# A change to a kernel

A Trainium2 kernel in raw Bass. Each change is traced through the code before it is run; then its result is given, and at the end why.

## The inputs

The reference program's inputs, by name, type and shape:

~~~text
x: float32 [64, 2048, 24, 12]
L0_conv_pe_w: float32 [2048, 768]
L0_conv_pe_b: float32 [768]
L0_conv_ln_g: float32 [768]
L0_conv_ln_b: float32 [768]
L0_conv_in_w: float32 [768, 3072]
L0_conv_conv_w: float32 [1536, 1, 3]
L0_conv_conv_b: float32 [1536]
L0_conv_A_log: float32 [1536, 16]
L0_conv_xproj_w: float32 [1536, 80]
L0_conv_dtproj_w: float32 [48, 1536]
L0_conv_dtproj_b: float32 [1536]
L0_conv_D_param: float32 [1536]
L0_conv_out_w: float32 [1536, 2048]
L1_conv_pe_w: float32 [2048, 768]
L1_conv_pe_b: float32 [768]
L1_conv_ln_g: float32 [768]
L1_conv_ln_b: float32 [768]
L1_conv_in_w: float32 [768, 3072]
L1_conv_conv_w: float32 [1536, 1, 3]
L1_conv_conv_b: float32 [1536]
L1_conv_A_log: float32 [1536, 16]
L1_conv_xproj_w: float32 [1536, 80]
L1_conv_dtproj_w: float32 [48, 1536]
L1_conv_dtproj_b: float32 [1536]
L1_conv_D_param: float32 [1536]
L1_conv_out_w: float32 [1536, 2048]
L2_conv_pe_w: float32 [2048, 768]
L2_conv_pe_b: float32 [768]
L2_conv_ln_g: float32 [768]
L2_conv_ln_b: float32 [768]
L2_conv_in_w: float32 [768, 3072]
L2_conv_conv_w: float32 [1536, 1, 3]
L2_conv_conv_b: float32 [1536]
L2_conv_A_log: float32 [1536, 16]
L2_conv_xproj_w: float32 [1536, 80]
L2_conv_dtproj_w: float32 [48, 1536]
L2_conv_dtproj_b: float32 [1536]
L2_conv_D_param: float32 [1536]
L2_conv_out_w: float32 [1536, 2048]
L3_conv_pe_W: float32 [2048, 768]
L3_conv_pe_b: float32 [768]
L3_conv_ln_g: float32 [768]
L3_conv_ln_b: float32 [768]
L3_conv_in_W: float32 [768, 3072]
L3_conv_conv_w: float32 [1536, 1, 3]
L3_conv_conv_b: float32 [1536]
L3_conv_xproj_W: float32 [1536, 80]
L3_conv_dt_W: float32 [48, 1536]
L3_conv_dt_b: float32 [1536]
L3_conv_A_log: float32 [1536, 16]
L3_conv_D_param: float32 [1536]
L3_conv_out_W: float32 [1536, 2048]
~~~

## The kernel

This version passes the check below. Parts that the changes do not touch are left out, as marked.

~~~python
from contextlib import ExitStack
import numpy as np
import concourse.bass as bass
from concourse import mybir
ALU = mybir.AluOpType
ACT = mybir.ActivationFunctionType
AX = mybir.AxisListType
F32 = mybir.dt.float32
P = 128
LAYERS = 4
B, C, H, W = 64, 2048, 24, 12
PIX = H * W
G3 = 3
T = G3 * G3
HID, INNER, STATE, RANK = 768, 1536, 16, 48
EPS = 1e-5
GN_GROUPS = 32
CJ = C // P
KH = HID // P
KI = INNER // P
DBC = RANK + 2 * STATE
HALVES = 2
HB = B // HALVES
TOK = HB * T
QB = 4
QG = B // QB
HG = HB // QB
CHUNKS = 4
JC = CJ // CHUNKS
CHUNK = JC * TOK
# ... lines 31 to 37 stand in the diff
WT = 12
XW = KI // 3
PEW = KH * CJ // WT
NZ = 4
MT = 4
XB = QB
FREE = 1
V_PEB, V_G, V_B = 0, KH, 2 * KH
V_CW = 3 * KH
V_CB = V_CW + 3 * KI
V_DTB = V_CB + KI
V_D = V_DTB + KI
V_A = V_D + KI
NV = V_A + KI * STATE
C_ID, C_BLK, C_ONE = 0, P, 2 * P
C_RS, C_PS, C_LE, C_EN, C_IE = (3 * P + T * n for n in range(5))
NC = 3 * P + 5 * T
def interpolation(n_out):
    src = np.clip((np.arange(n_out) + 0.5) * (G3 / n_out) - 0.5, 0.0, G3 - 1.0)
# ... lines 57 to 65 left out
def constants():
# ... lines 67 to 71 left out
    py = np.kron(np.eye(G3), np.ones((1, H // G3))) / (H // G3)
    px = np.kron(np.eye(G3), np.ones((1, W // G3))) / (W // G3)
    ly = np.array([(py @ ry @ u[k]) @ u[k] / n1[k] for k in range(G3)])
    lx = np.array([(px @ rx @ u[k]) @ u[k] / n1[k] for k in range(G3)])
    e = np.sqrt(np.outer(gy, gx)).ravel()
    lam = np.outer(ly, lx).ravel()
    n = np.outer(n1, n1).ravel()
    con = np.zeros((P, NC), np.float32)
    con[:, C_ID:C_ID + P] = np.eye(P)
    lanes = P // GN_GROUPS
    con[:, C_BLK:C_BLK + P] = np.kron(np.eye(GN_GROUPS), np.ones((lanes, lanes)))
    con[:, C_ONE:C_ONE + P] = 1.0 / HID
    en = 0.5 * e / n
    con[:, C_RS:C_RS + T] = 1 / (e * en)
    con[:, C_PS:C_PS + T] = e / (lam * n * (PIX // T)) / en
    con[:, C_LE:C_LE + T] = lam / e * en
    con[:, C_EN:C_EN + T] = en ** 2
    con[:, C_IE:C_IE + T] = en / e
    rmat = np.kron(ry, rx).T
    spread = np.zeros((P, PIX), np.float32)
    for i in range(QB):
        spread[32 * i:32 * i + T] = rmat
# ... lines 94 to 100 stand in the diff
STATE_STEP = [BACK_STEP[c * JC + JC - 1] + COPY_LAG for c in range(CHUNKS)]
CHUNK_STEP = [n + 2 for n in STATE_STEP]
SUM_STEP = [n + 1 for n in CHUNK_STEP]
GN_STEP = SUM_STEP[-1] + 1
VEC_STEP = GN_STEP
PE_STEP = [GN_STEP + n for n in (2, 3, 4, 6, 7, 8)]
LN_STEP = PE_STEP[-1] + 1
# ... lines 108 to 118 stand in the diff
    def __init__(self, back, here, front):
        self.steps = []
        for n in range(STEPS):
            todo = []
            if here:
                todo += [("z", m) for m in on(n, Z_STEP)]
            if back:
                todo += [("out", j) for j in on(n, BACK_STEP)]
            if here:
                todo += [("dt", m) for m in on(n, DT_STEP) if m >= MT]
            if front:
                todo += [("pe", m) for m in on(n, PE_STEP)]
                todo += [("in", i) for i in on(n, IN_STEP)]
                todo += [("xp", i) for i in range(KI // XW) if n == XP_STEP]
                todo += [("dt", m) for m in on(n, DT_STEP) if m < MT]
            self.steps.append(todo)
        every = [e for todo in self.steps for e in todo]
        self.product = {e: i for i, e in enumerate(e for e in every if e[0] != "xp")}
        self.chunks, self.at = [], []
        for n, todo in enumerate(self.steps):
            for kind, i in todo:
# ... lines 140 to 143 left out
                elif kind in ("out", "xp"):
                    self.chunks.append((kind, i, (kind, i)))
                    self.at.append(n)
                elif kind in ("in", "z") and i % 2 == 0:
                    self.chunks.append((kind, i, (kind, i + 1)))
                    self.at.append(n)
        assert not front or [e[0] for e in self.chunks[-WR:]] == ["xp"] * WR
        self.chunk = {(kind, i): n for n, (kind, i, _) in enumerate(self.chunks)}
# ... lines 152 to 154 left out
assert ROUND[0] % MB == 0 and ROUND[1] % WR == 0
class Order:
    def __init__(self, eng, sem):
        self.eng, self.sem, self.base, self.k = eng, sem, 0, 0
    def done(self, ins):
        ins.then_inc(self.sem, 1)
        self.k += 1
    def wait(self):
        self.eng.wait_ge(self.sem, self.base + self.k)
    def link(self, ins):
        self.done(ins)
        self.wait()
    def loop(self, start, end, per):
        return _OrderLoop(self, start, end, per)
class _OrderLoop:
# ... lines 170 to 178 left out
    def __exit__(self, *e):
        o = self.o
        if e[0] is None:
            assert o.k == self.per, (o.k, self.per)
        self.fori.__exit__(*e)
        o.base, o.k = self.base, self.k + (self.end - self.start) * self.per
def functionals(dve, o, S, M, ct, out, tmp, freed=None):
    a0, a1, a2, d0, d1, d2, m01, m23, a01, aw, dw, mdiff, msum = tmp
    for g, (a, d) in enumerate(((a0, d0), (a1, d1), (a2, d2))):
# ... lines 188 to 192 left out
    ins = dve.tensor_tensor(a01, a0, a1, ALU.add)
# ... lines 194 to 197 left out
    o.done(dve.scalar_tensor_tensor(aw, a1, 0.25, a0, ALU.mult, ALU.add))
    o.done(dve.tensor_tensor(out[3], d0, d1, ALU.add))
    o.done(dve.scalar_tensor_tensor(dw, d1, 0.75, d0, ALU.mult, ALU.add))
# ... lines 201 to 206 left out
    o.done(dve.scalar_tensor_tensor(out[4], a2, -2.0, a01, ALU.mult, ALU.add))
    o.done(dve.scalar_tensor_tensor(a0, a2, -1.25, aw, ALU.mult, ALU.add))
    o.done(dve.scalar_tensor_tensor(d0, d2, 0.25, dw, ALU.mult, ALU.add))
    o.wait()
    o.done(dve.scalar_tensor_tensor(out[2], mdiff, 3 * ct, a0, ALU.mult, ALU.add))
    o.done(dve.scalar_tensor_tensor(out[1], msum, -ct, d0, ALU.mult, ALU.add))
    o.wait()
FUNCTIONALS = 20
def to_points(dve, o, src, dst):
    o.done(dve.tensor_tensor(dst(0), src(0), src(2), ALU.add))
    o.done(dve.scalar_tensor_tensor(dst(1), src(2), -2.0, src(0), ALU.mult, ALU.add))
    o.wait()
    o.link(dve.tensor_tensor(dst(2), dst(0), src(1), ALU.subtract))
    o.link(dve.tensor_tensor(dst(0), dst(0), src(1), ALU.add))
def to_modes(dve, o, src, dst, ready=None):
# ... lines 222 to 224 left out
    o.link(dve.scalar_tensor_tensor(dst(2), src(1), -2.0, dst(0), ALU.mult, ALU.add))
# ... lines 226 to 228 left out
    else:
        o.link(last)
# ... lines 231 to 236 left out
def statistics(nc, sb, ps, sem, x, con_d, pr_d, s_d, cperp):
# ... lines 238 to 273 left out
    with nc.Block() as block:
# ... lines 275 to 318 left out
        def _(act):
# ... lines 320 to 322 left out
            def images(g, k):
                for i in range(QB):
                    act.wait_ge(x_full[i], (g + 1) * 16)
                    for n in range(2):
                        act.wait_ge(x_squared, FREE + (g * QB + i) * 2 + n)
                        act.activation(junk[:, 0:half], xb[:, i, n * half:(n + 1) * half], ACT.Square,
                                       accum_out=sumsq[:, bass.ds(g * QB + i, 1), n:n + 1]).then_inc(x_squared, 1)
                    act.wait_ge(x_squared, FREE + (g * QB + i + 1) * 2)
                    if i == 0:
                        act.wait_ge(ysum_free, FREE + g)
                    act.wait_ge(x_summed, g * QB + i + 1)
                    act.activation(ysum[:, k, i, :].rearrange("p (c n) -> p c n", c=CHUNKS), sums[:, i % 2, :, 0:JC * 6 * W],
                                   ACT.Copy).then_inc(ysum_full, 1)
            scales = energy_scales()
            def square(g):
                act.wait_ge(staged, g + 1)
                for k, scale in enumerate(scales):
                    ins = act.activation(sq_r[:].rearrange("p (j b k) -> p j b k", b=QB, k=T)[:, :, :, k], stage[:, 0, :, :, k],
                                         ACT.Square, scale=scale)
                ins.then_inc(r_squared, 1)
            images(0, 0)
            with act.Fori(0, QG // 2 - 1) as n:
                for k in range(2):
                    images(n * 2 + k + 1, 1 - k)
                    square(n * 2 + k)
            images(QG - 1, 1)
# ... lines 349 to 351 left out
        def _(dve):
# ... lines 353 to 355 left out
            def image(g, i):
# ... lines 357 to 363 left out
                o.done(dve.scalar_tensor_tensor(ymom[:, i, :], row_b[:, 0, :], 3.0, row_b[:, 1, :], ALU.mult, ALU.add))
# ... lines 365 to 372 left out
            def group(g, k, following):
# ... lines 374 to 389 left out
                st = stage[:].rearrange("p a j b (y x) -> p a b j y x", x=G3)
# ... lines 391 to 394 left out
                for kx in range(G3):
                    fx = (0, 3, 4)[kx]
                    dve.tensor_tensor(st[:, 0, :, :, :, kx], z[:, kx, :, :, 0:3], spread(rs[:, :, kx], 3), ALU.mult)
                    dve.tensor_tensor(st[:, 1, :, :, 0, kx], z[:, fx, :, :, 0],
                                      pscale[:, 0:1, kx].unsqueeze(1).broadcast_to([P, QB, CJ]), ALU.mult)
                    ins = dve.tensor_tensor(st[:, 1, :, :, 1:3, kx], z[:, fx, :, :, 3:5],
                                            spread(pscale[:, 1:3, kx], 2), ALU.mult)
# ... lines 402 to 404 left out
                        image(g + 1, i)
                dve.wait_ge(r_squared, g + 1)
                o.done(dve.tensor_reduce(esum[:], sq_r[:].rearrange("p (j b k) -> p b j k", b=QB, k=T), AX.XY, ALU.add))
                dve.wait_ge(x_squared, FREE + (g + 1) * QB * 2)
                sv2 = sumsq[:, bass.ds(g * QB, QB), :]
                o.link(dve.tensor_tensor(etot[:], sv2[:, :, 0], sv2[:, :, 1], ALU.add))
                dve.tensor_tensor(cperp[:, bass.ds(g * QB, QB)], etot[:], esum[:], ALU.subtract)
            for i in range(QB):
                image(0, i)
            with o.loop(0, QG // 2 - 1, 2 * per) as n:
                for k in range(2):
                    group(n * 2 + k, k, True)
            group(QG - 2, 0, True)
            group(QG - 1, 1, False)
def layers(nc, sb, ps, sem, con_d, vec_d, pe_d, in_d, xp_d, dt_d, out_d, pr_d, s_d, bc_d, cperp):
    con = sb("con", [P, NC], F32)
    vec = sb("vec", [P, 2, NV], F32)
    half_cw = sb("half_cw", [P, 4 * KI], F32)
    neg_a = sb("neg_a", [P, 2, KI * STATE], F32)
# ... lines 424 to 443 stand in the diff
    tok2 = xr[:, RING:RING + 2, :].rearrange("p k n -> p (k n)")[:, 0:KH * TOK]
    mm_ps = ps("mm_ps", [P, MB, 512], F32)
    ln_ps = ps("ln_ps", [P, 512], F32)
    gm_ps = ln_ps[:, 512 - HB:512]
    work_ps = ps("work_ps", [P, 3 * 512], F32)
    drive_ps = work_ps[:, 0:NS * TOK]
    wt_ps = work_ps[:, NS * TOK:(NS + 1) * TOK]
    ge_ps = ln_ps[:, 0:TOK]
    xp_ps = ln_ps
    con_full = sem("con_full")
    vec_full = sem("vec_full")
    w_full = [sem(f"w_full{i}") for i in range(WR)]
    pr_full = [sem(f"pr_full{i}") for i in range(2)]
    s_full = [sem(f"s_full{i}") for i in range(2)]
    s_stored = [sem(f"s_stored{i}") for i in range(2)]
    pr_added = [sem(f"pr_added{i}") for i in range(2)]
    bc_stored = sem("bc_stored")
    b_full = [sem(f"b_full{q}") for q in range(NQ)]
    c_full = [sem(f"c_full{q}") for q in range(NQ)]
    mm_done = sem("mm_done")
    mm_free = [sem(f"mm_free{i}") for i in range(MB)]
    r_sq = sem("r_sq")
    ge_done = sem("ge_done")
    gn_var, gn_std = sem("gn_var"), sem("gn_std")
    pn_ready = sem("pn_ready")
    tok_points, tok_biased = sem("tok_points"), sem("tok_biased")
    ln_sum, ln_std = sem("ln_sum"), sem("ln_std")
    tok_centred, tok_sq, tok_normed = sem("tok_centred"), sem("tok_sq"), sem("tok_normed")
    h_ready = sem("h_ready")
    xs_mid, conv_tanh, u_ready = sem("xs_mid"), sem("conv_tanh"), sem("u_ready")
    z_tanh = sem("z_tanh")
    xp_done, dbc_ready = sem("xp_done"), sem("dbc_ready")
    dtw_full = sem("dtw_full")
# ... lines 477 to 482 stand in the diff
    skips = sem("skips")
    yhat_ready = sem("yhat_ready")
    cgrp_sum, cgrp_read = sem("cgrp_sum"), sem("cgrp_read")
    sp_steps = sem("sp_steps")
    own_d, own_a = sem("dve_own"), sem("act_own")
    ident = con[:, C_ID:C_ID + P]
    LAST = LAYERS * HALVES - 1
    GROUPS = KI // MT
    def totals(h, m):
        return odd[:] if m % 2 else xy[:, h, KI * TOK:KI * TOK + NS * TOK]
    def p_and_r(h, c):
        return xr[:, h * CHUNKS + c:RING + c % 2 + 1:RING + c % 2 - h * CHUNKS - c, :]
# ... lines 495 to 501 stand in the diff
        def __init__(self, plan, s, l, h, before, rounds, back, here, front, ago=None):
            self.plan, self.s, self.l, self.h = plan, s, l, h
            self.products, self.chunks, self.turns = before[0], before[1], rounds * (ROUND[1] // WR)
            self.rounds, self.uses = rounds * ROUND[0], rounds * (ROUND[0] // MB)
            self.back, self.here, self.front, self.ago = back, here, front, ago
        def made(self, *e):
            return self.rounds + self.products + self.plan.product[e] + 1
        def bank(self, *e):
            n = self.products + self.plan.product[e]
            return n % MB, self.uses + n // MB
        def used(self, *e):
            n = self.products + self.plan.product[e]
            return [self.uses + (n + MB - k) // MB for k in range(MB)]
        def weights(self, *e):
            n = self.chunks + self.plan.chunk[e]
            return n % WR, self.turns + n // WR + 1
    def each_slot(run, loop):
        def after(*plans):
            return sum(len(p.product) for p in plans), sum(len(p.chunks) for p in plans)
# ... lines 521 to 532 left out
    with nc.Block() as block:
        @block.sync
        def _(sp):
# ... lines 536 to 543 left out
            def load_s(h, c):
                sp.dma_start(lds[:, c % 2, :], s_d[h, c]).then_inc(s_full[c % 2], 16)
            def store_s(t, h, c):
# ... lines 547 to 549 left out
                sp.dma_start(s_d[h, c], lds[:, c % 2, :]).then_inc(s_stored[c % 2], 16)
            def load_pr(t, s, h, c):
                if c < 2 and t.here is not None:
                    after(h_ready, s * KH)
                if c < 2 and t.back is not None:
                    after(scanned, t.s * STEPS)
# ... lines 556 to 587 left out
            def spread(s, h):
# ... lines 589 to 594 left out
                for q in range(NQ + 1):
                    if q < NQ:
                        if again:
                            after(driven, s * STEPS - NQ + q + 1)
                        states(slice(q * NS, (q + 1) * NS), b_full[q])
                    if q > 0:
                        if again:
                            after(weighted, s * STEPS - NQ + q)
                        states(slice(STATE + (q - 1) * NS, STATE + q * NS), c_full[q - 1])
            def run(t):
# ... lines 605 to 611 left out
                for n, (kind, i, _) in enumerate(plan.chunks):
                    if n == VEC_CHUNK and plan is MIDDLE:
                        load_vec(t, s, h)
                    if n == 2 and t.here is not None:
# ... lines 616 to 619 left out
                    if n == 2 and t.here is not None and t.front is not None:
# ... lines 621 to 624 left out
                    if (kind, i) == ("xp", 0):
                        if t.here is not None:
# ... lines 627 to 630 left out
                    elif plan is ENDING:
                        after(*finished(t.ago, t.ago.plan.chunks[n - WR][2]))
                    elif plan is not FIRST:
                        after(xp_done, KI // XW * t.s + n + 1)
                    w_d, l, c = {"out": (out_d, t.back, i), "pe": (pe_d, t.front, i), "in": (in_d, t.front, i // 2),
                                 "xp": (xp_d, t.front, i), "z": (in_d, t.here, KI // 2 + i // 2)}[kind]
                    src = row(w_d, l, c)
                    k = (t.chunks + n) % WR
                    sp.dma_start(wring[:, k, 0:src.shape[1]], src).then_inc(w_full[k], 16)
                state_upto(t, s, h, STEPS, done)
            each_slot(run, sp.Fori)
        @block.gpsimd
        def _(pool):
            half = NS // 2 * TOK
            def weigh(s, h, n):
                m, q = n // NQ, n % NQ
                v = st[:, n % NST, :].rearrange("p (n t) -> p n t", t=TOK)
                to = v if q else totals(h, m).rearrange("p (n t) -> p n t", t=TOK)
                if m == 0:
                    pool.wait_ge(c_full[q], (s + 1) * 16)
                pool.wait_ge(scanned, s * STEPS + n + 1)
                pool.tensor_tensor(to, v, bc[:, STATE + q * NS:STATE + (q + 1) * NS, :], ALU.mult).then_inc(weighted, 1)
            def add(s, h, n):
                pool.wait_ge(weighted, s * STEPS + n + 1)
                to, q = totals(h, n // NQ), n % NQ
                if n >= STEPS - NQ:
                    if q > 1:
# ... lines 658 to 664 stand in the diff
            def gate(t, m):
                s, u, yacc = t.s, us[:, t.h, m * TOK:(m + 1) * TOK], totals(t.h, m)
                if m < KI - 1:
                    pool.wait_ge(added, adds(s, m * NQ + NQ - 1) * 16)
                else:
                    pool.wait_ge(added_last, (s + 1) * (NQ - 1))
                pool.tensor_tensor(yacc[:, 0:half], yacc[:, 0:half], yacc[:, half:2 * half], ALU.add).then_inc(y_halved, 1)
                pool.wait_ge(y_halved, s * KI + m + 1)
                pool.tensor_tensor(yacc[:, 0:TOK], yacc[:, 0:TOK], yacc[:, TOK:2 * TOK], ALU.add).then_inc(y_summed, 1)
                pool.wait_ge(y_summed, s * KI + m + 1)
                pool.wait_ge(skips, s * KI + m + 1)
                pool.tensor_tensor(u, u, yacc[:, 0:TOK], ALU.add).then_inc(y_skipped, 1)
                k, uses = t.bank("z", m)
                pool.wait_ge(mm_free[k], FREE + uses + 1)
                pool.wait_ge(y_skipped, s * KI + m + 1)
                pool.tensor_tensor(u, u, zs[:, m % NZ, :], ALU.mult).then_inc(gated, 1)
            def add_state(t, h, c):
                for j in range(c * JC, (c + 1) * JC):
                    k, n = t.bank("out", j)
                    pool.wait_ge(mm_free[k], FREE + n + 1)
                pool.wait_ge(pr_full[c % 2], ((t.s + 1) * (CHUNKS // 2) + c // 2 + 1) * 32)
                pool.sem_inc(pool_steps, 1)
                pool.dma_start(p_and_r(h, c), twice(lds[:, c % 2, :]), accum_op=ALU.add).then_inc(pr_added[c % 2], 16)
            def run(t):
# ... lines 689 to 698 stand in the diff
                if t.here is not None:
                    add(t.s, t.h, STEPS - 1)
                    gate(t, KI - 1)
            each_slot(run, pool.Fori)
        @block.tensor
        def _(pe):
            pe.wait_ge(con_full, 16)
            blk = con[:, C_BLK:C_BLK + P]
            one = con[:, C_ONE:C_ONE + P]
            pe.matmul(ln_ps[:, 0:B], blk, cperp[:], start=True, stop=True).then_inc(cgrp_sum, 1)
            pe.wait_ge(cgrp_read, 1)
            def product(t, e, ksteps, lhs, rhs, plus=None):
                k, uses = t.bank(*e)
                pe.wait_ge(mm_free[k], FREE + uses)
                for n in range(ksteps):
                    ins = pe.matmul(mm_ps[:, k, 0:TOK], lhs(n), rhs(n), start=(n == 0), stop=(not plus and n == ksteps - 1))
                if plus:
                    ins = pe.matmul(mm_ps[:, k, 0:TOK], ident, plus(), start=False, stop=True)
                ins.then_inc(mm_done, 1)
# ... lines 718 to 721 left out
            def project(t, e):
                (kind, i), s, h, f, hf = e, t.s, t.h, t.s + 1, 1 - t.h
                if kind == "out":
# ... lines 725 to 727 left out
                    def state_before():
# ... lines 729 to 731 left out
                        return chunk4(lds[:, c % 2, :])[:, :, i % JC, :]
# ... lines 733 to 745 left out
                if kind == "in":
                    w = weights(t, kind, i - i % 2)[:, i % 2 * KH * P:]
                    def normed(n):
                        if i == 0:
                            pe.wait_ge(h_ready, f * KH + n + 1)
                        return hid[:, hf, n * TOK:(n + 1) * TOK]
                    product(t, e, KH, lambda n: w[:, n * P:(n + 1) * P], normed)
                if kind == "xp":
                    w = weights(t, kind, i)
                    for n in range(XW):
                        m = i * XW + n
                        if m % MT == 0:
                            pe.wait_ge(u_ready, f * GROUPS + m // MT + 1)
# ... lines 759 to 766 left out
                if kind == "z":
                    w = weights(t, kind, i - i % 2)[:, i % 2 * KH * P:]
                    product(t, e, KH, lambda n: w[:, n * P:(n + 1) * P], lambda n: hid[:, h, n * TOK:(n + 1) * TOK])
            def norm_sums(t, s, h, n):
                for c in on(n, SUM_STEP):
# ... lines 772 to 781 left out
                    for j in range(JC):
                        ins = pe.matmul(ge_ps, blk, rv[:, :, j, :], start=False,
                                        stop=(c == CHUNKS - 1 and j == JC - 1), skip_group_check=True)
                    ins.then_inc(ge_done, 1)
                for when, src, there in ((LN_STEP + 1, tok, tok_biased), (LN_STEP + 2, tok2, tok_sq)):
                    if n == when:
                        for m in range(KH):
                            pe.wait_ge(there, s * KH + m + 1)
                            ins = pe.matmul(ln_ps[:, 0:TOK], one, src[:, m * TOK:(m + 1) * TOK], start=(m == 0),
                                            stop=(m == KH - 1))
                        ins.then_inc(ln_sum, 1)
            def run(t):
                for n in range(STEPS):
# ... lines 795 to 800 left out
        def _(act):
            o = Order(act, own_a)
            def step_sizes(t, s, h, g):
                if g == 0:
                    act.wait_ge(u_ready, (s + 1) * GROUPS)
                for m in range(g * MT, (g + 1) * MT):
                    k = t.bank("dt", m)[0]
                    act.wait_ge(mm_done, t.made("dt", m))
                    act.activation(xy[:, h, m * TOK:(m + 1) * TOK], mm_ps[:, k, 0:TOK], ACT.Identity,
                                   bias=vec[:, h, V_DTB + m:V_DTB + m + 1]).then_inc(mm_free[k], 1)
                for k, uses in enumerate(t.used("dt", (g + 1) * MT - 1)):
                    act.wait_ge(mm_free[k], FREE + uses)
                act.wait_ge(delta_ready, FREE + s * GROUPS + g)
                o.link(act.activation(softp, xy[:, h, g * MT * TOK:(g + 1) * MT * TOK], ACT.Abs))
                o.link(act.activation(softp, softp, ACT.Exp, scale=-1.0))
                act.activation(softp, softp, ACT.Ln, bias=1.0).then_inc(sp_ready, 1)
            def front_step(t, s, h, n):
                if n == VEC_STEP:
                    act.wait_ge(vec_full, (s + 1) * 16)
                    o.done(act.activation(half_cw[:], vec[:, h, V_CW:V_CW + 4 * KI], ACT.Copy, scale=0.5))
                    o.link(act.activation(neg_a[:, h, :], vec[:, h, V_A:V_A + KI * STATE], ACT.Exp))
                    o.link(act.activation(neg_a[:, h, :], neg_a[:, h, :], ACT.Copy, scale=-1.0))
                for c in on(n, CHUNK_STEP):
                    if t.back is not None:
                        act.wait_ge(pr_added[c % 2], ((t.s - 1) * (CHUNKS // 2) + c // 2 + 1) * 16)
                    else:
                        act.wait_ge(pr_full[c % 2], (s * (CHUNKS // 2) + c // 2 + 1) * 32)
                    act.activation(ldr[c % 2], ldr[c % 2], ACT.Square).then_inc(r_sq, 1)
                if n == GN_STEP:
                    act.wait_ge(gn_var, s + 1)
                    act.activation(small[:, 3, :], small[:, 3, :], ACT.Sqrt).then_inc(gn_std, 1)
                if n == LN_STEP:
                    act.wait_ge(tok_points, s + 1)
                    for m in range(KH):
                        v = tok[:, m * TOK:(m + 1) * TOK]
                        act.activation(v, v, ACT.Identity, bias=vec[:, h, V_PEB + m:V_PEB + m + 1]).then_inc(tok_biased, 1)
                if n == LN_STEP + 1:
                    act.wait_ge(tok_centred, s + 1)
                    for m in range(KH):
                        v = slice(m * TOK, (m + 1) * TOK)
# ... lines 841 to 847 stand in the diff
                        act.activation(hid[:, h, v], tok[:, v], ACT.Identity, scale=vec[:, h, V_G + m:V_G + m + 1],
                                       bias=vec[:, h, V_B + m:V_B + m + 1]).then_inc(h_ready, 1)
                for i in on(n, IN_STEP):
                    act.wait_ge(mm_done, t.made("in", i))
                    act.activation(us[:, h, i * TOK:(i + 1) * TOK], mm_ps[:, t.bank("in", i)[0], 0:TOK], ACT.Identity,
                                   scale=half_cw[:, i * 3 + 1:i * 3 + 2],
                                   bias=half_cw[:, i + 3 * KI:i + 3 * KI + 1]).then_inc(xs_mid, 1)
                for g in on(n, TANH_STEP):
                    some = slice(g * MT * TOK, (g + 1) * MT * TOK)
                    for k, uses in enumerate(t.used("in", g * MT + MT - 1)):
                        act.wait_ge(mm_free[k], FREE + uses)
                    act.activation(xy[:, h, some], us[:, h, some], ACT.Tanh).then_inc(conv_tanh, 1)
                if n == XP_STEP:
                    act.wait_ge(xp_done, KI // XW * (s + 1))
                    act.activation(dbc[:], xp_ps[0:DBC, 0:TOK], ACT.Copy).then_inc(dbc_ready, 1)
                if n == DT_STEP[0]:
                    step_sizes(t, s, h, 0)
            def copy_out(t, n):
                for j in on(n - COPY_LAG, BACK_STEP):
                    c, k = j // JC, t.bank("out", j)[0]
                    act.wait_ge(mm_done, t.made("out", j))
                    act.activation(chunk4(lds[:, c % 2, :])[:, :, j % JC, :],
                                   mm_ps[:, k, 0:TOK].rearrange("p (g n) -> p g n", g=HG), ACT.Copy).then_inc(mm_free[k], 1)
            def factors(s, h, n, func, bias):
                m, q = n // NQ, n % NQ
                if n == 0:
                    act.wait_ge(dA_zero, 1)
                if n % (MT * NQ) == 0:
                    act.wait_ge(delta_ready, FREE + s * GROUPS + n // (MT * NQ) + 1)
                if n >= NDA or not isinstance(s, int) or s > 0:
                    act.wait_ge(scanned, s * STEPS + n - NDA + 1)
                d = xy[:, h, m * TOK:(m + 1) * TOK].rearrange("p (b t) -> p b t", t=T)[:, :, 1:T]
                for t in range(NS):
                    v = dA[:, n % NDA, t * TOK:(t + 1) * TOK].rearrange("p (b t) -> p b t", t=T)[:, :, 1:T]
                    a = m * STATE + q * NS + t
                    ins = act.activation(v, d, func, bias=bias, scale=neg_a[:, h, a:a + 1])
                ins.then_inc(dA_ready, 1)
            def ahead(s, l, h, n):
                if isinstance(l, int):
                    factors(s, h, n, *((ACT.Exp, 0.0) if l < LAYERS - 1 else (ACT.Identity, 1.0)))
                elif h == 1:
                    factors(s, h, n, ACT.Exp, 0.0)
                else:
                    with act.If(l < LAYERS - 1):
                        factors(s, h, n, ACT.Exp, 0.0)
                    with act.Else():
                        factors(s, h, n, ACT.Identity, 1.0)
# ... lines 895 to 904 stand in the diff
                        for g in range(1, GROUPS):
                            if n == DT_STEP[g * MT] + SIZES_LAG:
                                step_sizes(t, t.s, t.h, g)
                    if t.front is not None:
                        front_step(t, t.s + 1, 1 - t.h, n)
                    if here and n % NQ == SKIP_STEP:
                        m = n // NQ
                        u = us[:, t.h, m * TOK:(m + 1) * TOK]
                        act.wait_ge(driven, t.s * STEPS + m * NQ + 1)
                        act.activation(u, u, ACT.Identity, bias=0.0, scale=vec[:, t.h, V_D + m:V_D + m + 1]).then_inc(skips, 1)
                    if here:
                        for m in on(n - 1, Z_STEP):
                            act.wait_ge(mm_done, t.made("z", m))
                            if m >= NZ or not isinstance(t.s, int) or t.s > 0:
                                act.wait_ge(gated, t.s * KI + m - NZ + 1)
                            act.activation(zs[:, m % NZ, :], mm_ps[:, t.bank("z", m)[0], 0:TOK], ACT.Tanh,
                                           scale=0.5).then_inc(z_tanh, 1)
            each_slot(run, lambda a, b: o.loop(a, b, HALVES * (3 + 2 * GROUPS)))
        @block.vector
        def _(dve):
# ... lines 925 to 932 left out
            en = con[:, C_EN:C_EN + T].unsqueeze(1).broadcast_to([P, HB, T])
            dve.wait_ge(cgrp_sum, 1)
            dve.tensor_scalar(cgrp[:], ln_ps[:, 0:B], 1.0, None, ALU.mult).then_inc(cgrp_read, 1)
            dve.wait_ge(cgrp_read, 1)
            def images(v):
                return v.rearrange("p (b t) -> p b t", t=T)
            def read_out(t, *e):
                for k, uses in enumerate(t.used(*e)):
                    dve.wait_ge(mm_free[k], FREE + uses)
            def back_step(t, s, h, n):
                if n == YHAT_STEP:
                    modes(s, h, GROUPS - 1)
            def step_sizes(s, h, g):
                dve.wait_ge(sp_ready, s * GROUPS + g + 1)
                v = xy[:, h, g * MT * TOK:(g + 1) * MT * TOK]
                dve.scalar_tensor_tensor(v, v, 0.0, softp, ALU.max, ALU.add).then_inc(delta_ready, 1)
            def front_step(t, s, h, n):
                mean, esum, _, var, _ = (small[:, i, :] for i in range(5))
                mean_ps, mm2_ps, rstd_ps = (work_ps[:, (NS + 1) * TOK + i * HB:(NS + 1) * TOK + (i + 1) * HB] for i in range(3))
                if n == GN_STEP:
# ... lines 953 to 962 stand in the diff
                    dve.tensor_scalar(var, rstd_ps, 1.0 / (C // GN_GROUPS * PIX), EPS, ALU.mult, ALU.add).then_inc(gn_var, 1)
                    for c in range(CHUNKS):
                        v = xy[:, h, c * CHUNK:(c + 1) * CHUNK].rearrange("p (g j b k) -> p g j b k", j=JC, b=QB, k=T)[:, :, :, :, 0]
                        mb = mean_ps.rearrange("p (g b) -> p g b", b=QB).unsqueeze(2).broadcast_to([P, HG, JC, QB])
                        o.done(dve.tensor_tensor(v, v, mb, ALU.subtract))
                if n == GN_STEP + 1:
                    dve.wait_ge(gn_std, s + 1)
                    o.link(dve.reciprocal(rstd_ps, var))
                    if t.here is not None:
                        dve.wait_ge(scanned, (s - 1) * STEPS + n + 1)
                    scale = drive_ps[:, 0:TOK]
                    o.link(dve.tensor_scalar(images(scale), rstd_ps.unsqueeze(2).broadcast_to([P, HB, T]), 1.0, None, ALU.mult))
                    for c in range(CHUNKS):
                        v = chunk4(xy[:, h, c * CHUNK:(c + 1) * CHUNK])
                        rb = scale.rearrange("p (g n) -> p g n", g=HG).unsqueeze(2).broadcast_to([P, HG, JC, QB * T])
                        dve.tensor_tensor(v, v, rb, ALU.mult).then_inc(pn_ready, 1)
                for m in on(n - 1, PE_STEP):
                    k = t.bank("pe", m)[0]
                    dve.wait_ge(mm_done, t.made("pe", m))
                    dve.tensor_tensor(images(tok[:, m * TOK:(m + 1) * TOK]), images(mm_ps[:, k, 0:TOK]), le,
                                      ALU.mult).then_inc(mm_free[k], 1)
                tk = tok.rearrange("p (m n) -> p m n", n=TOK)
                def over_m(v):
                    return v.unsqueeze(1).broadcast_to([P, KH, TOK])
                if n == LN_STEP:
                    read_out(t, "pe", KH - 1)
                    to_points(dve, o, along_x(tok, KH * HB), along_x(tok2, KH * HB))
                    yi, yo = along_y(tok2, KH * HB), along_y(tok, KH * HB)
                    o.done(dve.tensor_tensor(yo(0), yi(0), yi(2), ALU.add))
                    o.done(dve.scalar_tensor_tensor(yo(1), yi(2), -2.0, yi(0), ALU.mult, ALU.add))
                    o.wait()
                    o.link(dve.tensor_tensor(yo(2), yo(0), yi(1), ALU.subtract))
                    dve.tensor_tensor(yo(0), yo(0), yi(1), ALU.add).then_inc(tok_points, 1)
                if n == LN_STEP + 1:
                    dve.wait_ge(ln_sum, 2 * s + 1)
                    dve.tensor_tensor(tk, tk, over_m(ln_ps[:, 0:TOK]), ALU.subtract).then_inc(tok_centred, 1)
                if n == LN_STEP + 2:
                    dve.wait_ge(ln_std, s + 1)
# ... lines 1001 to 1007 stand in the diff
                    k = t.bank("in", i)[0]
                    dve.wait_ge(xs_mid, s * KI + i + 1)
                    uv, pv = images(us[:, h, i * TOK:(i + 1) * TOK]), images(mm_ps[:, k, 0:TOK])
                    o.link(dve.scalar_tensor_tensor(uv[:, :, 1:T], pv[:, :, 0:T - 1], half_cw[:, i * 3:i * 3 + 1],
                                                    uv[:, :, 1:T], ALU.mult, ALU.add))
                    dve.scalar_tensor_tensor(uv[:, :, 0:T - 1], pv[:, :, 1:T], half_cw[:, i * 3 + 2:i * 3 + 3],
                                             uv[:, :, 0:T - 1], ALU.mult, ALU.add).then_inc(mm_free[k], 1)
                for g in on(n, TANH_STEP):
                    some = slice(g * MT * TOK, (g + 1) * MT * TOK)
                    dve.wait_ge(conv_tanh, s * GROUPS + g + 1)
                    dve.scalar_tensor_tensor(us[:, h, some], xy[:, h, some], 1.0, us[:, h, some], ALU.add, ALU.mult
                                             ).then_inc(u_ready, 1)
                if n == STEPS - 1:
                    step_sizes(s, h, 0)
            def drive(t, s, h, n):
                m, q = n // NQ, n % NQ
                if t.front is not None:
                    if n == GN_STEP + 2:
                        dve.wait_ge(pn_ready, (s + 2) * CHUNKS)
                    if n == LN_STEP + 3:
                        dve.wait_ge(tok_normed, s + 2)
                if n == 0:
                    dve.wait_ge(u_ready, (s + 1) * GROUPS)
                if n % (MT * NQ) == 0:
                    dve.wait_ge(delta_ready, FREE + s * GROUPS + n // (MT * NQ) + 1)
                if q == 0:
                    tile = slice(m * TOK, (m + 1) * TOK)
                    o.link(dve.tensor_tensor(wt_ps, xy[:, h, tile], us[:, h, tile], ALU.mult))
                if m == 0:
                    dve.wait_ge(b_full[q], (s + 1) * 16)
                if n > 0 or not isinstance(s, int) or s > 0:
                    dve.wait_ge(scanned, s * STEPS + n)
                dve.tensor_tensor(drive_ps.rearrange("p (n t) -> p n t", t=TOK), bc[:, q * NS:(q + 1) * NS, :],
                                  wt_ps.unsqueeze(1).broadcast_to([P, NS, TOK]), ALU.mult).then_inc(driven, 1)
            def recurrence(t, s, h, n):
                drive(t, s, h, n)
                dve.wait_ge(dA_ready, s * STEPS + n + 1)
                if n >= NST or not isinstance(s, int) or s > 0:
                    if (n - NST) % NQ == 0:
# ... lines 1047 to 1052 stand in the diff
                dve.tensor_tensor_scan(st[:, n % NST, :], dA[:, n % NDA, :], drive_ps, 0.0, ALU.mult, ALU.add).then_inc(scanned, 1)
            def modes(s, h, g):
                dve.wait_ge(gated, s * KI + (g + 1) * MT)
                some = slice(g * MT * TOK, (g + 1) * MT * TOK)
                uv, tmp = us[:, h, some], xy[:, h, some]
                to_modes(dve, o, along_x(uv, MT * HB), along_x(tmp, MT * HB))
                to_modes(dve, o, along_y(tmp, MT * HB), along_y(uv, MT * HB), yhat_ready if g == GROUPS - 1 else None)
            def run(t):
                s, h = t.s, t.h
                for n in range(STEPS):
                    if t.here is not None:
                        recurrence(t, s, h, n)
                        if n % (MT * NQ) == MODES_STEP and n > MT * NQ:
                            modes(s, h, n // (MT * NQ) - 1)
                        for m in on(n - 2, Z_STEP):
                            dve.wait_ge(z_tanh, s * KI + m + 1)
                            k = t.bank("z", m)[0]
                            dve.scalar_tensor_tensor(zs[:, m % NZ, :], zs[:, m % NZ, :], 1.0, mm_ps[:, k, 0:TOK],
                                                     ALU.add, ALU.mult).then_inc(mm_free[k], 1)
                    if t.back is not None:
                        back_step(t, s - 1, 1 - h, n)
                    if t.front is not None:
                        front_step(t, s + 1, 1 - h, n)
                    if t.here is not None:
                        for g in range(1, GROUPS):
                            if n == DT_STEP[g * MT] + SIZES_LAG + 2:
                                step_sizes(s, h, g)
            per = 7 + 4 + 2 + 7 + 1 + KI + KI + 8 * (KI // MT) - 1
            each_slot(run, lambda a, b: o.loop(a, b, HALVES * per))
def apply(nc, sb, ps, sem, x, con_d, spread_d, s_d, out):
# ... lines 1083 to 1110 left out
    with nc.Block() as block:
# ... lines 1112 to 1183 left out
        def _(dve):
# ... lines 1185 to 1190 left out
            def points_of(k, uses):
# ... lines 1192 to 1194 left out
                o.link(dve.tensor_tensor(v, v, ie, ALU.mult))
# ... lines 1196 to 1236 left out
def kernel(**inputs):
# ... lines 1238 to 1247 left out
    arrays = {
# ... lines 1249 to 1251 left out
        "vec": np.stack([np.concatenate([cols(w["pe_b"], KH), cols(w["ln_g"], KH), cols(w["ln_b"], KH),
                                         cols(w["conv_w"], KI), cols(w["conv_b"], KI), cols(w["dtproj_b"], KI),
                                         cols(w["D_param"], KI), cols(w["A_log"], KI)], axis=1) for w in ls]),
        "pe": np.stack([w["pe_w"].reshape(P, CJ, KH, P).transpose(2, 1, 0, 3).reshape(PEW, WT, P, P)
                        .transpose(0, 2, 1, 3).reshape(PEW, P, WT * P) for w in ls]),
        "inp": np.stack([w["in_w"].reshape(KH, P, KI, 2, P).transpose(2, 1, 3, 0, 4).reshape(KI, P, 2 * KH * P) for w in ls]),
# ... lines 1258 to 1267 left out
~~~

## The check

Each version is built for the chip and then run in the instruction-level simulator with its race detector on. The run must end, and the outputs must be finite and agree with the reference within bounds. A version can fail by a data race, a semaphore race, a deadlock, NaN or inf, wrong values, a read of memory that it has not written, or a refusal by the build. The simulator fills memory that was never written with NaN and refuses most reads of bytes that still belong to an earlier tile. The race detector takes semaphore waits and drains, with what follows from them, as order. Queue order serves between TensorE's matmuls and transposes, except in the row-tile case below; on another engine it does not order a compute instruction's write after an earlier compute instruction's read, whatever the distance. It also counts as data races, when nothing orders them, two engines on one PSUM bank and 32-partition quadrant, reads included; two matmuls from different row tiles of one tiling mode into one bank and quadrant; and two Pool instructions in which different Q7 cores both read or both write the same 16 partitions, the cores being counted from each operand's start partition. A wait on an engine's compute instruction covers its earlier compute instructions. Most reads of SBUF or PSUM bytes last written under another tensor's name are refused, padding included.

## Change 1, to the kernel above

~~~diff
--- before.py
+++ after.py
@@ -31,7 +31,7 @@
 PACK = JC * QB * T
 NQ = 4
 NS = STATE // NQ
-NDA, NST = 2, 4
+NDA, NST = 3, 4
 STEPS = KI * NQ
 MB = 4
 WR = 3
@@ -94,7 +94,7 @@
     return con, spread
 YHAT_STEP = 1
 VEC_CHUNK = 8
-MODES_STEP = 3
+MODES_STEP = 4
 SKIP_STEP = 1
 BACK_STEP = [4, 5, 6, 7, 7, 8, 9, 10, 12, 13, 13, 14, 14, 15, 16, 17]
 COPY_LAG = 2
@@ -108,11 +108,11 @@
 IN_STEP = [LN_STEP + n for n in (4, 4, 5, 5, 6, 6, 7, 7, 8, 8, 9, 9)]
 TANH_STEP = [IN_STEP[g * MT + MT - 1] + 2 for g in range(KI // MT)]
 XP_STEP = TANH_STEP[-1]
-DT_STEP = [[XP_STEP + 1, 8, 21][m // MT] for m in range(KI)]
+DT_STEP = [[XP_STEP + 1, 8, 18][m // MT] for m in range(KI)]
 SIZES_LAG = 2
 Z_STEP = [n for n in (0, 5, 13, GN_STEP + 1, LN_STEP, IN_STEP[-1] + 1) for _ in range(2)]
 assert DT_STEP[0] < STEPS - 2
-assert all((m - NZ) * NQ + 6 <= n <= m * NQ + 2 for m, n in enumerate(Z_STEP))
+assert all((m - NZ) * NQ + 7 <= n <= m * NQ + 2 for m, n in enumerate(Z_STEP))
 def on(n, steps):
     return [i for i, at in enumerate(steps) if at == n]
 class Plan:
@@ -424,20 +424,20 @@
     wring = sb("wring", [P, WR, WT * P], F32)
     dtw = sb("dtw", [RANK, INNER], F32)
     xr = sb("xr", [P, HALVES * CHUNKS + 2, CHUNK], F32)
-    tok = sb("tok", [P, KH * TOK], F32)
     lds = sb("lds", [P, 2, CHUNK], F32)
     us = sb("us", [P, 2, KI * TOK], F32)
     hid = sb("hid", [P, 2, KH * TOK], F32)
     zs = sb("zs", [P, NZ, TOK], F32)
     dbc = sb("dbc", [DBC, TOK], F32)
-    softp = tok[:, 0:MT * TOK]
+    softp = sb("softp", [P, MT * TOK], F32)[:, :]
+    tok = lds[:, :, :].rearrange("p k n -> p (k n)")[:, 0:KH * TOK]
+    rexp = softp[:, 0:TOK]
     bc = sb("bc", [P, 2 * STATE, TOK], F32)
     dA = sb("dA", [P, NDA, NS * TOK], F32)
     st = sb("st", [P, NST, NS * TOK], F32)
     odd = sb("odd", [P, NS * TOK], F32)
     cgrp = sb("cgrp", [P, B], F32)
     small = sb("small", [P, 5, HB], F32)
-    rexp = sb("rexp", [P, TOK], F32)
     RING = HALVES * CHUNKS
     xy = xr[:, 0:RING, :].rearrange("p (h c) n -> p h (c n)", h=HALVES)
     ldr = [xr[:, RING + k, :] for k in range(2)]
@@ -477,6 +477,7 @@
     sp_ready, delta_ready = sem("sp_ready"), sem("delta_ready")
     dA_zero, dA_ready = sem("dA_zero"), sem("dA_ready")
     driven, scanned = sem("driven"), sem("scanned")
+    added_first = sem("added_first")
     weighted, added, added_last = sem("weighted"), sem("added"), sem("added_last")
     pool_steps = sem("pool_steps")
     y_halved, y_summed, y_skipped, gated = sem("y_halved"), sem("y_summed"), sem("y_skipped"), sem("gated")
@@ -495,7 +496,7 @@
     def twice(v):
         return v.unsqueeze(1).broadcast_to([P, 2, CHUNK])
     def adds(s, n):
-        return s * (KI - 1) * (NQ - 1) + n // NQ * (NQ - 1) + n % NQ
+        return s * (KI - 1) * (NQ - 2) + n // NQ * (NQ - 2) + n % NQ - 1
     def chunk4(buf):
         return buf.rearrange("p (g j n) -> p g j n", j=JC, n=QB * T)
     class Slot:
@@ -658,7 +659,12 @@
                         pool.wait_ge(added_last, s * (NQ - 1) + q - 1)
                     pool.tensor_tensor(to, to, st[:, n % NST, :], ALU.add).then_inc(added_last, 1)
                     return
-                if q > 1:
+                if q == 1:
+                    pool.tensor_tensor(to, to, st[:, n % NST, :], ALU.add).then_inc(added_first, 1)
+                    return
+                if q == 2:
+                    pool.wait_ge(added_first, s * (KI - 1) + n // NQ + 1)
+                else:
                     pool.wait_ge(added, adds(s, n - 1) * 16)
                 pool.sem_inc(pool_steps, 1)
                 pool.dma_start(to, st[:, n % NST, :], accum_op=ALU.add).then_inc(added, 16)
@@ -689,10 +695,13 @@
                 for n in range(STEPS):
                     if t.here is not None:
                         weigh(t.s, t.h, n)
-                        if n > 0 and (n - 1) % NQ:
+                        m, q = n // NQ, n % NQ
+                        if q in (1, 2):
+                            add(t.s, t.h, n)
+                        if q == 0 and m > 0:
                             add(t.s, t.h, n - 1)
-                        elif n > NQ:
-                            gate(t, n // NQ - 1)
+                        if q == 2 and m > 0:
+                            gate(t, m - 1)
                     if t.back is not None and t.front is not None:
                         for c in on(n, STATE_STEP):
                             add_state(t, 1 - t.h, c)
@@ -841,7 +850,7 @@
                         act.activation(tok2[:, v], tok[:, v], ACT.Square).then_inc(tok_sq, 1)
                 if n == LN_STEP + 2:
                     act.wait_ge(ln_sum, 2 * s + 2)
-                    act.activation(rexp[:], ln_ps[:, 0:TOK], ACT.Sqrt, bias=EPS).then_inc(ln_std, 1)
+                    act.activation(rexp, ln_ps[:, 0:TOK], ACT.Sqrt, bias=EPS).then_inc(ln_std, 1)
                     act.wait_ge(tok_normed, s + 1)
                     for m in range(KH):
                         v = slice(m * TOK, (m + 1) * TOK)
@@ -895,10 +904,11 @@
             def run(t):
                 here = t.here is not None
                 if here:
-                    ahead(t.s, t.l, t.h, 0)
+                    for n in range(NDA - 1):
+                        ahead(t.s, t.l, t.h, n)
                 for n in range(STEPS):
-                    if here and n + 1 < STEPS:
-                        ahead(t.s, t.l, t.h, n + 1)
+                    if here and n + NDA - 1 < STEPS:
+                        ahead(t.s, t.l, t.h, n + NDA - 1)
                     if t.back is not None:
                         copy_out(t, n)
                     if here:
@@ -953,10 +963,10 @@
                     dve.wait_ge(ge_done, (s + 1) * CHUNKS)
                     o.done(dve.tensor_scalar(mean, gm_ps, 1.0 / (C // GN_GROUPS), None, ALU.mult))
                     o.done(dve.tensor_scalar(mean_ps, gm_ps, 1.0 / (C // GN_GROUPS), None, ALU.mult))
-                    o.done(dve.tensor_tensor(images(rexp[:]), images(ge_ps), en, ALU.mult))
+                    o.done(dve.tensor_tensor(images(rexp), images(ge_ps), en, ALU.mult))
                     o.wait()
                     o.done(dve.tensor_tensor(mm2_ps, mean, mean_ps, ALU.mult))
-                    o.link(dve.tensor_reduce(rstd_ps, images(rexp[:]), AX.X, ALU.add))
+                    o.link(dve.tensor_reduce(rstd_ps, images(rexp), AX.X, ALU.add))
                     o.done(dve.tensor_tensor(esum, rstd_ps, cgrp[:, h * HB:(h + 1) * HB], ALU.add))
                     o.wait()
                     o.link(dve.scalar_tensor_tensor(rstd_ps, mm2_ps, -float(C // GN_GROUPS) * (0.25 * PIX / T ** 2), esum, ALU.mult, ALU.add))
@@ -1001,7 +1011,7 @@
                     if t.here is not None:
                         dve.wait_ge(scanned, (s - 1) * STEPS + n + 1)
                     scale = drive_ps[:, 0:TOK]
-                    o.link(dve.reciprocal(scale, rexp[:]))
+                    o.link(dve.reciprocal(scale, rexp))
                     dve.wait_ge(tok_centred, s + 1)
                     dve.tensor_tensor(tk, tk, over_m(scale), ALU.mult).then_inc(tok_normed, 1)
                 for i in on(n - 1, IN_STEP):
@@ -1047,6 +1057,8 @@
                         dve.wait_ge(weighted, s * STEPS + n - NST + 1)
                     elif n < NST:
                         dve.wait_ge(added_last, (s - 1) * (NQ - 1) + (n - NST) % NQ)
+                    elif (n - NST) % NQ == 1:
+                        dve.wait_ge(added_first, s * (KI - 1) + (n - NST) // NQ + 1)
                     else:
                         dve.wait_ge(added, adds(s, n - NST) * 16)
                 dve.wait_ge(driven, s * STEPS + n + 1)
~~~

### Trace

**Step 1. The hunks.**
- `NDA` goes 2 to 3: `dA` gains a slot.
- `MODES_STEP` goes 3 to 4.
- `DT_STEP` group 2 moves 21 to 18; the Z assert goes to +7.
- `tok` becomes a view of `lds`, `softp` its own tensor, `rexp` a view of `softp`.
- New semaphore `added_first`; `adds` counts two DMAs per m.
- Pool `add`: q==1 is a tensor_tensor, q==2 waits for it, q==3 waits for the DMA of q==2.
- Pool `run`: adds at q 1 and 2 at once, q 3 one step later, gate at q==2.
- ACT `run`: factors run `NDA - 1` ahead.
- DVE: `rexp` loses `[:]`; the `st` reuse wait gains an `added_first` branch.

**Step 2. Schedule numbers.** STEPS=48, TOK=288, CHUNK=1152. STATE_STEP=[9,12,16,19], CHUNK_STEP=[11,14,18,21], SUM_STEP=[12,15,19,22], GN_STEP=23, PE_STEP=[25,26,27,29,30,31], LN_STEP=32, IN_STEP 36 to 41, XP_STEP=43, DT_STEP=[44,8,18]. Z_STEP is 0,0,5,5,13,13,24,24,32,32,42,42. Lower bounds: m=4 gives 7<=13, m=5 gives 11<=13, m=11 gives 35<=42. Upper: m=10 gives 42<=42. Both asserts hold.

**Step 3. Space.** The growth is 1152 bytes: +4608 `dA`, +4608 `softp`, -6912 `tok`, -1152 `rexp`. The layer tensors in bytes: con 1716, vec 2256, half_cw 192, neg_a 1536, wring 18432, dtw 6144, xr 46080, lds 9216, us 27648, hid 13824, zs 4608, dbc 1152, softp 4608, bc 36864, dA 13824, st 18432, odd 4608, cgrp 256, small 640. The sum is 212036. With `cperp` at 256 it is 212292, against about 208 KiB, the usable figure in the Trainium skill's SBUF page. It fits by about 500 bytes, unless a left-out line allocates more.

**Step 4. Does the `dA` ring of 3 count right?** `factors` waits `scanned, s*STEPS + n - NDA + 1`. In the first slot n=3 waits for 1, the scan of n=0. In slot s, n=0 waits for s*48-2, the scan of old n=45; 48 is divisible by 3, so that is slot 0. n=1 waits for s*48-1, old n=46. ACT issues n=0 and 1 first, then n+2 at step n, up to 47: each once. At step 14 it needs `delta_ready` of group 1, which DVE gives at step 12, whose `step_sizes` came at ACT step 10. No cycle. The zeroing of the third slot is in left-out lines.

**Step 5. Pool additions.** Every n with q≠0 is added once: 1 and 2 at their own step, 3 at step 4, 45 and 46 at their own, 47 after the loop. `added_first` rises 11 times a slot; n=45 takes the `added_last` branch. DVE at n=5 waits for s*11+1, the addition of n=1. At n=47, n-NST=43 has q=3, and `adds` gives s*22+22. At n=6 it gives s*22+1, at n=7 s*22+2. At n=1 with s>0 the `n < NST` branch is taken first, giving (s-1)*3+1. The q==3 DMA waits for the q==2 DMA, and q==2 waits for the Pool addition, so accumulates into `to` never overlap. `pool.wait_ge(weighted, s * STEPS + n + 1)` orders q==1 after both multiplies.

**Step 6. Gate against reuse of totals.** gate(3) now runs at Pool step 18. It waits `adds(s, 15)*16`, and that DMA is issued at step 16. weigh(20), q=0 of m=5, writes the same `odd` buffer that gate(3) reads. The last read is the `y_skipped` instruction, and the gate waits for it before its final multiply. DVE's modes(0) at step 20 needs gate(3), which needs scans through 18 only. gate(10) at step 46 needs z10, released by DVE at 44. ACT at 43 for z11 needs gate(7), at Pool step 34. Nothing cycles.

**Step 7. dt group 2 at step 18.** dt8 to dt11 take the banks of out12 to out15. The last copy is at ACT step 19; before it ACT waits on nothing PE issues later (its step 18 square needs `pr_added` only). ACT consumes at 20 and DVE at 22. The written range is xy tiles 8 to 11, while modes(0) at step 20 touches tiles 0 to 3. Clean.

**Step 8. `rexp` over `softp`.** DVE reads `softp` at the end of step 22 and writes `rexp` at 23. Queue order does not serve for that. However, at step 23 `dve.wait_ge(driven, s * STEPS + n + 1)` waits on the drive issued after the read, so it covers it. ACT's Sqrt at 34 comes behind `ln_sum`, and DVE's reciprocal read is covered by `tok_normed` before ACT's Abs at 44. DVE has read group 0's values at 47 before the next slot's group 1, by `delta_ready`. The views share the tensor name, and their slices are legal.

**Step 9. `tok` over `lds`: who still uses `lds` at DVE step 26?** The view is 1728 elements: all of `lds[:, 0]` and 576 of `lds[:, 1]`. The first write is at step 26: `dve.wait_ge(mm_done, t.made("pe", m))`, then tensor_tensor into `tok`. Earlier users in a middle slot:
- PE reads in `state_before` and ACT copies: Pool waits `mm_free` before `add_state`.
- The Pool accumulate DMA reads `lds`: `pr_added`, then ACT Square, `r_sq`, PE and `ge_done`, which DVE waits for at 23. The r_sq wait is in left-out lines, but the chain is plausible.
- The SP store `sp.dma_start(s_d[h, c], lds[:, c % 2, :]).then_inc(s_stored[c % 2], 16)` reads `lds` for c=2 and c=3, after ACT steps 16 and 19.

The store's read is released by `s_stored`. No printed DVE, ACT, PE or Pool line waits on it. `pr_added` belongs to a different DMA; the DMA page says nothing orders separate DMAs short of the completion semaphore.

**Step 10. Could SP carry that order to DVE?** DVE's chain to SP runs through the "pe" weights, `w_full`. It helps if SP waited for `s_stored` of c=2 and c=3 before issuing the weights of pe0 (range of `lds[:, 0]`) and pe4, pe5 (tiles 1152 to 1727, `lds[:, 1]`). The natural need for those two counts was the next `load_s` into each slot, in the next slot's prologue. The lines 556 to 587 that place these waits are left out and unchanged, so they were written when `tok` had its own bytes.

**Step 11. The reverse direction.** Does the next `load_s` wait for the last `tok` read? `load_pr` has `after(h_ready, s * KH)` for c<2, which covers ACT's last read of `tok`. `load_s` has no wait of its own; it is safe if SP reaches it behind `load_pr`. The order of the two calls is left out.

**Step 12. Weighing.** Counts, banks, rings, space and the `rexp` view all close on printed lines. The riskiest new access is DVE's multiply into `tok` at step 26 and later, over bytes that SP's state store of chunks 2 and 3 reads, with no printed wait on `s_stored` between them. The forecast is a data race on `lds`, reduced in confidence because the left-out SP lines may hold the wait.

Verdict before the run: it fails with a data race (chance of passing: 46 in 100).

### Result

The version failed with a semaphore race.

~~~text
SemaphoreRace: Pool (I-2502) increments semaphore 173:added from 32 to 48 and is not ordered after DVE (I-10640)'s wait for it >= 32, which can be met by Pool (I-2492) (incremented it to 32) and also by this update: on hardware the wait may pass after either.
~~~

## Trying a fix

DVE's wait for `added` >= 32 is the `st` reuse wait at n=7: `adds(0, 3)` is 2. I-2492, which reaches 32, is the DMA of n=3, issued at Pool step 4. I-2502, from 32 to 48, is the DMA of n=6, issued at step 6. The change made q==2 wait only for `added_first`, and `if q in (1, 2)` runs before `gate(t, m - 1)`, whose wait for n=3 formerly preceded the next m's first DMA. So both DMAs can be in flight, ordered neither after each other nor after DVE's wait. The gate's own `added` wait has the same slip, and so has every m boundary, the slot boundary included. A repair must order each q==2 DMA after all earlier `added` increments. A wait at the issue covers every waiter without moving the gate; `adds(s, n - 1)` is exactly that count.

~~~diff
--- before.py
+++ after.py
@@ -665,5 +665,5 @@
                 if q == 2:
                     pool.wait_ge(added_first, s * (KI - 1) + n // NQ + 1)
-                else:
+                if n > 2 or not isinstance(s, int) or s > 0:
                     pool.wait_ge(added, adds(s, n - 1) * 16)
                 pool.sem_inc(pool_steps, 1)
~~~

For q==2, `adds(s, n - 1)` gives s*22 + 2m, all earlier DMAs; for q==3 it is unchanged. Every increment of `added` then follows those before it, so all waits on it are safe. The guard omits only a wait for zero. No cycle arises, since the gate in the same step needs that count anyway. No space is added. The main risk is a fault hidden so far: `tok` over `lds` against SP's stores of chunks 2 and 3, whose ordering lines are left out. Chance of passing: 60 in 100.

The patched version passed the check.

The passing run confirms that ordering each q==2 DMA after the earlier ones closes the race; the patched version was not run on a chip. It cures the fault and gives up the overlap of two accumulates that write different totals. One claim in the cause is false: "every m boundary, the slot boundary included". `gate(t, 10)` at step 46 already waits for the last `added` DMA, and m=11 counts on `added_last`. "A repair must" is too strict as well: by the code, one semaphore for even m and one for odd m, each with its own counts, would also do, since `gate(t, m - 2)` waits before the DMAs of m (not run). The argument against a cycle names a gate in the same step, which m=0 lacks; in a later slot the count for m=0 is the one that `gate(t, 10)` of the slot before has already waited for.

## Why change 1 failed

The Trainium skill's DMA page gives the rule: two DMAs in flight that share a semaphore can fill each other's count. Before the change, gate(0) at Pool step 5 waited for 48 before the DMA of n=5 at step 6. A chip would be harmed too: scan 7 could overwrite `st` slot 3 while the DMA of n=3 still reads it (not run).

The trace in hindsight. Step 5 went wrong. It recounted what each `added` wait expects and checked that accumulates into one `to` do not overlap, but never asked whether two DMAs on `added` could be in flight together. Those of n=3 and n=6 write different totals, so that check could not see them. Step 6 placed the gates at q==2 but not their place after the add in the same step. Listing Pool's calls from step 4 to 6 as add(3), add(5), add(6), gate(0) shows no wait for 32 before the DMA of n=6. Step 12's claim that counts close was therefore too strong: the totals were right, the order of the increments was not.

The race on `lds` against `s_stored`, forecast from steps 9 and 10, did not show. The patched version keeps that `tok` view and the same store, and it passed, so step 12's forecast was wrong; the order that the detector found must rest on lines that are left out, and cannot be checked here. A simulator pass does not itself settle the chip. The space sum, the `dA` ring and the dt schedule recount correctly.

To carry over. When a change reorders DMAs that share a completion semaphore, or swaps one for a compute instruction, check for each wait on it that every increment it does not count is ordered after that wait, or after the increments that it counts, even if the DMAs write different buffers. Waiting for the full earlier count before each DMA is issued is one way to get this.
